# A change to a kernel

A Trainium2 kernel in raw Bass. Each change is traced through the code before it is run; then its result is given, and at the end why.

## The inputs

From the reference program:

~~~python
kernel_name = 'mk_cond_seq_d1_seqx_r4_96e6b1'
~~~

The reference program's inputs, by name, type and shape:

~~~text
x: float32 [8, 512, 256]
cond_1024: float32 [8, 256]
L0_cond_Wc: float32 [256, 1536]
L0_cond_bc: float32 [1536]
L0_cond_Wq: float32 [256, 256]
L0_cond_bq: float32 [256]
L0_cond_Wk: float32 [256, 256]
L0_cond_bk: float32 [256]
L0_cond_Wv: float32 [256, 256]
L0_cond_bv: float32 [256]
L0_cond_Wo: float32 [256, 256]
L0_cond_bo: float32 [256]
L0_cond_W1: float32 [256, 1024]
L0_cond_b1: float32 [1024]
L0_cond_W2: float32 [1024, 256]
L0_cond_b2: float32 [256]
~~~

## The kernel

This version passes the check below. Parts that the changes do not touch are left out, as marked.

~~~python
from contextlib import ExitStack
import concourse.bass as bass
from concourse import mybir
F32 = mybir.dt.float32
F32R = mybir.dt.float32r
BF16 = mybir.dt.bfloat16
ALU = mybir.AluOpType
ACT = mybir.ActivationFunctionType
AXX = mybir.AxisListType.X
NB, S, H = 8, 512, 256
NH, DH = 16, 16
MLP = 4 * H
P = 128
KC = H // P
TT = S // P
JT = MLP // P
QPARTS = (0, 0, 1, 1, 0, 2)
KPARTS = (0, 1, 0, 1, 2, 0)
NSLOT = len(QPARTS)
MROW = NSLOT * DH
KROWS = MROW + 2
G = 4
NG = NH // G
STEPS = NG * TT
EPS = 1e-5
QK_BANKS = (4, 5, 2, 3)
C_BLOCKS = (1, 1) + (3,) * (STEPS - 3) + (4,)
TURN_BLOCKS, QK_BLOCKS, V_BLOCKS = (1, 1), (0, 1, 0, 1), (0, 1, 0, 1)
UP_BLOCKS, DOWN_BLOCKS = (1, 1, 1), (2, 2, 2, 2, 2, 0, 0, 0)
assert sum(map(sum, (C_BLOCKS, TURN_BLOCKS, QK_BLOCKS, V_BLOCKS, UP_BLOCKS, DOWN_BLOCKS))) == NH * TT
HALF, EXTRA = NH * TT // 2, 7
OLD_BLOCKS = (5,) * 5 + (0,) * (STEPS - 5)
NEW_BLOCKS = (0,) * 5 + (4,) * (STEPS - 5)
OLD_TURN = 4
assert HALF + EXTRA + sum(OLD_BLOCKS) == NH * TT and OLD_TURN < STEPS // 2
WO_AT, LN2_AT, TURN_AT = 2, 5, 5
HB, HR = 2, 3
SH1, SC1, G1, SH2, SC2, G2 = range(6)
def dit_block(nc, x, c, Wc, bc, Wq, bq, Wk, bk, Wv, bv, Wo, bo, W1, b1, W2, b2, out,
              c6_scr, parts_scr, y_scr, r_scr):
    with ExitStack() as ctx:
        def sb(name, shape, dt=F32):
            return ctx.enter_context(nc.sbuf_tensor(name, shape, dt))
        def sem(name):
            return ctx.enter_context(nc.semaphore(name))
        ps = ctx.enter_context(nc.psum_tensor("ps", [P, 8, 512], F32))
# ... lines 47 to 58 left out
        mod = sb("mod", [P, 12, NB])
        xa = sb("xa", [P, TT, H])
        xn = [xa, sb("xn2", [P, TT, H])]
        stats = [sb(f"stats{n}", [P, TT, 6]) for n in (1, 2)]
        mv = [sb(f"mv{n}", [P, TT, 2]) for n in (1, 2)]
# ... lines 64 to 78 left out
        prob = sb("prob", [P, 2, G, S])
# ... lines 80 to 114 left out
        part_h = sem("part_h")
        rest_done = sem("rest_done")
        part_m = sem("part_m")
        part_l = sem("part_l")
        parts_written = [sem(f"parts_written_{n}") for n in "qk"]
        stack_loaded = sem("stack_loaded")
# ... lines 121 to 156 left out
        def schedule(step, engine):
            for i in (-2, -1, 0, 1):
                step(i, i % 2)
            with engine.Fori(2, 5, 2) as i:
                step(i, 0)
                step(i + 1, 1)
            for i in (6, 7, 8):
                step(i, i % 2)
        def runs(i, lag):
            return not isinstance(i, int) or 0 <= i + lag < NB
        def later(i, lag, n):
            return not isinstance(i, int) or i + lag >= n
        def final(b):
            return isinstance(b, int) and b == NB - 1
        def z_of(n, b):
            return rb if n == 1 and final(b) else z[n]
        def zh_of(n, b):
            return zh[0] if final(b) else zh[n]
        def zl_of(n, b):
            return zl[0] if final(b) else zl[n]
        def xn_of(n, b):
            return xd if n == 1 and final(b) else xn[n]
        def x1_of(b):
            return xa if final(b) else x1
        def c_blocks(i, s):
            return (OLD_BLOCKS[s], NEW_BLOCKS[s]) if isinstance(i, int) and i == 0 else (0, C_BLOCKS[s])
        def tail_blocks(i):
            new = NEW_BLOCKS if isinstance(i, int) and i == 0 else C_BLOCKS
            return NH * TT - sum(map(sum, (new, TURN_BLOCKS, QK_BLOCKS, V_BLOCKS)))
        def early(i):
            return isinstance(i, int) and i < 0
        block = ctx.enter_context(nc.Block())
        @block.sync
        def _(sp):
            sp.dma_start(stage[0:NB, 1, 0:H], c).then_inc(c_loaded, 16)
            for k in range(KC):
                sp.dma_start(wc_half[k], Wc[k * P:(k + 1) * P, :]).then_inc(wc_loaded, 16)
            sp.dma_start(xa[:], x[0].rearrange("(t p) f -> p t f", p=P)).then_inc(xa_loaded, 16)
            sp.dma_start(stage[0:NB, 1, 256:256 + 6 * H], bc.rearrange("(o f) -> o f", o=1).broadcast_to([NB, 6 * H]))\
                .then_inc(bc_loaded, 16)
            for n, w in enumerate((Wq, Wk, Wv, Wo)):
                sp.dma_start(stage[:, 0, n * 512:(n + 1) * 512].rearrange("p (c f) -> p c f", c=KC),
                             w.rearrange("(c p) f -> p c f", p=P)).then_inc(wqkvo_loaded, 16)
            at = 0
            for b, rows in ((bq, KC), (bk, KC), (bv, KC), (b1, JT)):
                sp.dma_start(stage[at:at + rows, 1, 1792:1920], b.rearrange("(c p) -> c p", p=P)).then_inc(bias_loaded, 16)
                at += rows
            sp.dma_start(mlp_stage[:, 0:2048].rearrange("p (c f) -> p c f", c=KC), W1.rearrange("(c p) f -> p c f", p=P))\
                .then_inc(wmlp_loaded, 16)
            sp.dma_start(mlp_stage[:, 2048:4096].rearrange("p (c f) -> p c f", c=JT), W2.rearrange("(c p) f -> p c f", p=P))\
                .then_inc(wmlp_loaded, 16)
            for d, b in ((bo_b, bo), (b2_b, b2)):
                sp.dma_start(d[:], b.rearrange("(o f) -> o f", o=1).broadcast_to([P, H])).then_inc(wmlp_loaded, 16)
            sp.wait_ge(prep_dve, 4)
            sp.dma_start(c6_scr[:], stage[0:NB, 1, 256:256 + 6 * H]).then_inc(c6_written, 16)
            def step(i, par):
                if runs(i, 2) and later(i, 2, 1) and not early(i) or early(i) and not later(i, 2, 1):
                    b = i + 3 if early(i) else i + 2
                    sp.wait_ge(tp_done[0], b)
                    sp.dma_start(xa[:], x[bass.ds(b, 1)].rearrange("o (t p) f -> p (o t) f", p=P)).then_inc(xa_loaded, 16)
                if runs(i, 0):
                    if later(i, 0, 1):
                        sp.wait_ge(x1_done, i)
                    sp.dma_start(xd[:], x[bass.ds(i, 1)].rearrange("o (t p) f -> p (o t) f", p=P)).then_inc(xd_loaded, 16)
                    sp.dma_start(ga[:], c6_scr[bass.ds(i, 1), G1 * H:(G1 + 1) * H].broadcast_to([P, H])).then_inc(ga_loaded, 16)
                if runs(i, -1):
                    if later(i, -1, 1):
                        sp.wait_ge(o_gated, i - 1)
                    sp.dma_start(gm[:], c6_scr[bass.ds(i - 1, 1), G2 * H:(G2 + 1) * H].broadcast_to([P, H])).then_inc(gm_loaded, 16)
                def load_maxima(first, last, loaded):
                    for n in range(2):
                        sp.dma_start(qst[1 - par][MROW + n:MROW + n + 1, first:last, :],
                                     mrow[0:last - first, n, :]).then_inc(loaded, 16)
                if runs(i, 0) and not later(i, 0, 1):
                    sp.wait_ge(mrow_done, 2)
                    for n in range(2):
                        sp.dma_start(qst[par][MROW + n:MROW + n + 1, NH // 2:NH, :], mrow[0:NH // 2, n, :]).then_inc(m_loaded, 16)
                if runs(i, 0):
                    for g in range(NG):
                        sp.wait_ge(y_evac, NG * i + g + 1)
                        sp.dma_start(y_scr[G * g:G * (g + 1)].rearrange("h r s -> (h r) s"), ysb[:, g % 2, :]).then_inc(y_written[g % 2], 16)
                    for n in range(2):
                        sp.wait_ge(y_written[n], 32 * i + 32)
                    sp.dma_start(den, y_scr[:, DH, :].rearrange("h (a s) -> h a s", s=NH * S // P)).then_inc(den_loaded, 16)
                    sp.wait_ge(xg_done, i + 1)
                    for k in range(KC):
                        sp.dma_start(yc[:, k, :], y_scr[8 * k:8 * k + 8, 0:DH, :]).then_inc(yc_loaded, 16)
                def write_parts(b, j):
                    sp.wait_ge(part_l, 4 * b + j + 1)
                    m = j % 2
                    sp.dma_start(parts_scr[j // 2, :, m * P:(m + 1) * P, :].rearrange("n p s -> p n s"),
                                 parts[:, j, :, :]).then_inc(parts_written[j // 2], 16)
                def load_stack(b, w):
                    sp.wait_ge(parts_written[w], 32 * b + 32)
                    for slot in range(NSLOT):
                        stk, which = (qst, QPARTS) if w == 0 else (kst, KPARTS)
                        sp.dma_start(stk[par][slot * DH:(slot + 1) * DH, :, :],
                                     parts_scr[w, which[slot]].rearrange("(h d) s -> d h s", d=DH)).then_inc(stack_loaded, 16)
                if early(i) and later(i, 2, 1):
                    sp.wait_ge(stack_loaded, 192)
                if runs(i, 2):
                    write_parts(i + 2, 0)
                    write_parts(i + 2, 1)
                if runs(i, 0):
                    sp.wait_ge(rec_done, i + 1)
                    sp.dma_start(r_scr.rearrange("h (a s) -> (h a) s", s=NH * S // P), rec).then_inc(r_written, 16)
                if runs(i, 2):
                    write_parts(i + 2, 2)
                    write_parts(i + 2, 3)
                if runs(i, 0):
                    sp.wait_ge(r_written, 16 * i + 16)
                    for k in range(KC):
                        sp.dma_start(rb[:, k, :], r_scr[8 * k:8 * k + 8].unsqueeze(1).broadcast_to([8, DH, S])).then_inc(rb_loaded, 16)
                if runs(i, 2):
                    if early(i) and later(i, 2, 1):
                        sp.wait_ge(c6_written, 16)
                        sp.wait_ge(prep_pe, 4)
                        sp.wait_ge(w_split, 2)
                    load_stack(i + 2, 0)
                    if early(i) and later(i, 2, 1):
                        sp.wait_ge(const_set, 6)
                    load_stack(i + 2, 1)
                if early(i) and runs(i, 1):
                    sp.wait_ge(half_rows, 2)
                    load_maxima(0, NH // 2, half_loaded)
                elif runs(i, 1):
                    sp.wait_ge(mrow_done, 2 * i + 4)
                    load_maxima(0, NH, m_loaded)
                if runs(i, -1):
                    sp.wait_ge(o_done, i)
                    sp.dma_start(out[bass.ds(i - 1, 1)].rearrange("o (t p) f -> p (o t) f", p=P), osb[:]).then_inc(out_written, 16)
            schedule(step, sp)
            sp.wait_ge(out_written, 16 * NB)
        @block.gpsimd
        def _(pool):
            pool.memset(ident[:], 0.0).then_inc(ident_set, 1)
            pool.wait_ge(ident_set, 1)
            pool.affine_select(out=ident[:], in_=ident[:], compare_op=ALU.not_equal, fill=1.0, base=0,
                               pattern=[[-1, P]], channel_multiplier=1).then_inc(ident_set, 1)
            pool.memset(warm[:], 0.0).then_inc(warm_set, 1)
            pool.memset(mhalf[:], -0.5).then_inc(const_set, 1)
            pool.wait_ge(const_set, 1)
            pool.memset(kst[0][MROW:KROWS, :, :], -1.0).then_inc(const_set, 1)
            pool.wait_ge(const_set, 2)
            pool.memset(vaug[1][:, :, :, DH:], 1.0).then_inc(const_set, 1)
            pool.wait_ge(const_set, 3)
            def mlp_weights():
                pool.wait_ge(w_split, 4)
                pool.tensor_tensor(w1[1][:].rearrange("p c f -> p (c f)"), mlp_stage[:, 0:2048],
                                   w1[0][:].rearrange("p c f -> p (c f)").bitcast(F32), ALU.subtract).then_inc(const_set, 1)
                pool.tensor_tensor(w2[1][:].rearrange("p c f -> p (c f)"), mlp_stage[:, 2048:4096],
                                   w2[0][:].rearrange("p c f -> p (c f)").bitcast(F32), ALU.subtract).then_inc(const_set, 1)
                pool.wait_ge(const_set, 6)
                pool.memset(kst[1][MROW:KROWS, :, :], -1.0).then_inc(const_set, 1)
            def norm(n, b):
                pool.wait_ge(stat_done[n], 3 * b + 3)
                pool.tensor_tensor(rstd[n][:], vare[n][:], mhalf[:], ALU.pow).then_inc(rstd_done[n], 1)
            def z_lo(n, b):
                pool.wait_ge(zh_done[n], 2 * b + 2)
                pool.tensor_tensor(zl[n][:], z[n][:], zh[n][:].bitcast(F32), ALU.subtract).then_inc(zl_done[n], 1)
            def step(i, par):
                if runs(i, -1) and not final(i - 1):
                    norm(1, i - 1)
                if runs(i, 2):
                    norm(0, i + 2)
                if early(i) and not later(i, 2, 1):
                    pool.wait_ge(prep_pe, 2)
                    pool.memset(vaug[0][:, :, :, DH:], 1.0).then_inc(const_set, 1)
                def add_b2():
                    pool.wait_ge(gm_loaded, 16 * i)
                    pool.wait_ge(yh_done, i)
                    pool.wait_ge(yl_done, i)
                    pool.tensor_tensor(gbias, gm[:], b2_b[:], ALU.mult).then_inc(gb2_done, 1)
                    pool.wait_ge(gb2_done, i)
                    pool.wait_ge(xn_done[1], i)
                    pool.tensor_tensor(x1_of(i - 1)[:], x1_of(i - 1)[:], gbias.unsqueeze(1).broadcast_to([P, TT, H]),
                                       ALU.add).then_inc(x1g_done, 1)
                if runs(i, -1) and not final(i - 1):
                    add_b2()
                if runs(i, 0):
                    pool.wait_ge(ga_loaded, 16 * i + 16)
                    if later(i, 0, 1):
                        pool.wait_ge(x1g_done, i)
                    pool.tensor_tensor(gbias, ga[:], bo_b[:], ALU.mult).then_inc(gbo_done, 1)
                    pool.wait_ge(gbo_done, i + 1)
                    pool.wait_ge(xd_loaded, 16 * i + 16)
                    pool.tensor_tensor(xd[:], xd[:], gbias.unsqueeze(1).broadcast_to([P, TT, H]), ALU.add).then_inc(xg_done, 1)
                if runs(i, 2):
                    b = i + 2
                    for j in range(4):
                        if j == 2 and runs(i, -1):
                            z_lo(1, i - 1)
                        pool.wait_ge(part_m, 4 * b + j + 1)
                        pool.tensor_tensor(parts[:, j, 2, :], rest[:, j % 2, :], parts[:, j, 1, :], ALU.subtract).then_inc(part_l, 1)
                    if early(i) and later(i, 2, 1):
                        mlp_weights()
                if runs(i, -1):
                    b = i - 1
                    for j in range(JT):
                        pool.wait_ge(hh_done, JT * b + j + 1)
                        pool.tensor_tensor(hl[:, j % HR, :], hb[:, j % HB, :], hh[:, j % HR, :].bitcast(F32), ALU.subtract).then_inc(hl_done, 1)
                        if final(i) and j == LN2_AT:
                            norm(1, i)
                        if final(b) and j == JT // 2:
                            add_b2()
            schedule(step, pool)
        @block.scalar
        def _(act):
            act.wait_ge(warm_set, 1)
            act.wait_ge(prep_pe, 1)
            act.activation(z[0][:, 0, 0:KC * NB], ps[:, 0, 0:KC * NB], ACT.Exp, scale=-1.0).then_inc(prep_act, 1)
            def load_table(func):
                act.activation(warm[:, 1:2], warm[:, 0:1], func)
            def modulate(n, b, banks, shift, scale):
                act.wait_ge(tp_done[n], b + 1)
                if n == 1 and later(b, 3, 3) and (not isinstance(b, int) or b + 3 < NB):
                    act.wait_ge(zl_done[0], b + 4)
                if n == 0 and later(b, -4, 0):
                    act.wait_ge(hl_done, JT * (b - 3))
                if n == 1 and final(b):
                    act.wait_ge(yn_done, NB)
                elif n == 1 and later(b, -1, 0):
                    act.wait_ge(hl_done, JT * b)
                if n == 0 and later(b, 0, 1):
                    act.wait_ge(zl_done[0], b)
                for k in range(KC):
                    act.activation(z_of(n, b)[:, k, :], ps[:, banks + k, :], ACT.Identity, bias=mod[:, 2 * shift + k, bass.ds(b, 1)],
                                   scale=mod[:, 2 * scale + k, bass.ds(b, 1)]).then_inc(z_done[n], 1)
            def evacuate_y(b, g):
                act.wait_ge(pv_done, STEPS * b + TT * g + TT)
                if g >= 2:
                    act.wait_ge(y_written[g % 2], 32 * b + 16)
                elif later(b, 0, 1):
                    act.wait_ge(yn_done, b)
                act.activation(ysb[:, g % 2, :], ps[:, 4 + g % 2, :], ACT.Copy).then_inc(y_evac, 1)
            def step(i, par):
                if runs(i, 0):
                    for w in range(2):
                        act.wait_ge(parts_written[w], 32 * (i + 2) if runs(i, 1) else 32 * NB)
                    for s in range(STEPS):
                        for p in range(2):
                            act.wait_ge(st_done, 32 * i + 2 * s + p + 1)
                            if s >= 2:
                                act.wait_ge(pv_done, STEPS * i + s - 1)
                            elif later(i, 0, 1):
                                act.wait_ge(pv_done, STEPS * i)
                            act.activation(prob[:, s % 2, 2 * p:2 * p + 2, :], ps[:, 2 * p:2 * p + 2, :], ACT.Exp,
                                           scale=1.0 / DH).then_inc(exp_done, 1)
                        if s >= 5 and s % TT == 1:
                            evacuate_y(i, s // TT - 1)
                if runs(i, 2):
                    if not later(i, 2, 1):
                        act.wait_ge(prep_dve, 7)
                    modulate(0, i + 2, 2, SH1, SC1)
                if runs(i, 0):
                    evacuate_y(i, NG - 1)
                if runs(i, -1) and not final(i - 1):
                    modulate(1, i - 1, 0, SH2, SC2)
                if runs(i, 2):
                    b = i + 2
                    for j in range(4):
                        act.wait_ge(qk_done, 4 * b + j + 1)
                        if j % 2 == 0 and later(i, 2, 1) and not runs(i, 0):
                            act.wait_ge(parts_written[j // 2], 32 * b)
                        act.activation(parts[:, j, 0, :], ps[:, QK_BANKS[j], :], ACT.Identity,
                                       bias=bqk[:, j // 2, j % 2:j % 2 + 1]).then_inc(part_h, 1)
                    for n in range(2):
                        act.wait_ge(v_done, 2 * b + n + 1)
                        act.activation(vaug[par][:, 2 * n:2 * n + 2, :, 0:DH],
                                       ps[:, 4 + n, :].rearrange("p (t h d) -> p t h d", t=2, d=DH), ACT.Copy).then_inc(vaug_done, 1)
                if early(i) and not later(i, 2, 1):
                    act.wait_ge(wmlp_loaded, 64)
                    act.activation(w1[0][:].rearrange("p c f -> p (c f)"), mlp_stage[:, 0:2048], ACT.Copy).then_inc(w_split, 1)
                    act.activation(w2[0][:].rearrange("p c f -> p (c f)"), mlp_stage[:, 2048:4096], ACT.Copy).then_inc(w_split, 1)
                if runs(i, -1):
                    b = i - 1
                    if not final(b):
                        load_table(ACT.Gelu)
                    for j in range(JT):
                        act.wait_ge(w1_done, JT * b + j + 1)
                        if j >= HB or final(b):
                            act.wait_ge(hl_done, JT * b + j - HB + 1)
                        else:
                            act.wait_ge(zl_done[1], i)
                        act.activation(hb[:, j % HB, :], ps[:, 4 + j % 2, :], ACT.Gelu, bias=b1_t[:, j:j + 1]).then_inc(gelu_done, 1)
                    if runs(i, 1):
                        load_table(ACT.Exp)
                    if final(i):
                        modulate(1, i, 6, SH2, SC2)
            schedule(step, act)
        @block.tensor
        def _(pe):
            def three(out_, ah, al, bh, bl, start, stop=True):
                for n, (a, b) in enumerate(((ah, bh), (ah, bl), (al, bh))):
                    m = pe.matmul(out_, a, b, start=start and n == 0, stop=stop and n == 2, skip_group_check=True)
                return m
            pe.wait_ge(ident_set, 2)
            pe.wait_ge(c_loaded, 16)
            for k in range(KC):
                m = pe.transpose(ps[:, 0, k * NB:(k + 1) * NB], stage[0:NB, 1, k * P:(k + 1) * P], ident[0:NB, 0:NB])
            m.then_inc(prep_pe, 1)
            pe.wait_ge(prep_dve, 3)
            pe.wait_ge(wc_loaded, 16 * KC)
            for n in range(3):
                for k in range(KC):
                    m = pe.matmul(ps[0:NB, 1 + n, :], z[0][:, 1, k * NB:(k + 1) * NB], wc_half[k][:, n * 512:(n + 1) * 512],
                                  start=k == 0, stop=k == KC - 1)
            m.then_inc(prep_pe, 1)
            pe.wait_ge(prep_dve, 4)
            for n in range(12):
                m = pe.transpose(ps[:, 4, n * NB:(n + 1) * NB], stage[0:NB, 1, 256 + n * P:256 + (n + 1) * P], ident[0:NB, 0:NB])
            m.then_inc(prep_pe, 1)
            pe.wait_ge(bias_loaded, 64)
            nb = 3 * KC + JT
            pe.transpose(ps[:, 5, 0:nb], stage[0:nb, 1, 1792:1920], ident[0:nb, 0:nb]).then_inc(prep_pe, 1)
            def transposes(n, b, bank):
                pe.wait_ge(xn_done[n], b + 1)
                for k in range(KC):
                    for t in range(TT):
                        m = pe.transpose(ps[:, bank + k, t * P:(t + 1) * P], xn_of(n, b)[:, t, k * P:(k + 1) * P], ident[:])
                m.then_inc(tp_done[n], 1)
            block_at = [0]
            def scores(i, par, blocks, banks=(6, 7)):
                for _ in range(blocks if runs(i, 1) else 0):
# ... lines 481 to 483 left out
                    if n >= len(banks):
                        pe.wait_ge(max_done, 64 * (i + 1) + n - len(banks) + 1)
                    elif n == 0:
                        pe.wait_ge(stack_loaded, 192 * (i + 2))
                        if later(i, 1, 1):
# ... lines 489 to 491 left out
            def turn_maxima(i, first=0, last=NH, turned=mt_done, bank=6):
                if runs(i, 1):
                    pe.wait_ge(max_done, 64 * (i + 1) + TT * last)
                    if bank == 4:
                        pe.wait_ge(vaug_done, 4)
                    for t in range(TT):
                        m = pe.transpose(ps[0:last - first, bank, t * P:(t + 1) * P], mx[:, t, first:last], ident[:])
                    m.then_inc(turned, 1)
            def pv(b, par, s):
                g, kt = s // TT, s % TT
                pe.wait_ge(exp_done, 32 * b + 2 * s + 2)
                if kt == 0:
                    if g >= 2:
                        pe.wait_ge(y_evac, NG * b + g - 1)
                    elif later(b, 0, 1):
                        pe.wait_ge(x1_gated, b)
                for q in range(G):
                    m = pe.matmul(ps[32 * q:32 * q + 32, 4 + g % 2, :], vaug[par][:, kt, G * g + q, :], prob[:, s % 2, q, :],
                                  start=kt == 0, stop=kt == TT - 1, skip_group_check=True)
                m.then_inc(pv_done, 1)
            def transposed_scores(b, par, s, p):
                g, kt = s // TT, s % TT
                for q in (2 * p, 2 * p + 1):
                    m = pe.matmul(ps[:, q, :], kst[par][0:KROWS, G * g + q, kt * P:(kt + 1) * P],
                                  qst[par][0:KROWS, G * g + q, :], start=True, stop=True)
                m.then_inc(st_done, 1)
            def first_transposed(b, par):
                if later(b, 0, 1):
                    pe.wait_ge(m_loaded, 32 * (b + 1))
                else:
                    pe.wait_ge(half_loaded, 32)
                pe.wait_ge(part_l, 4 * (b + 2) if runs(b, 1) else 4 * NB)
                if later(b, 0, 2):
                    pe.wait_ge(o_gated, b - 1)
                for p in range(2):
                    transposed_scores(b, par, 0, p)
            def step(i, par):
                has_b, has_c, has_a, has_mlp = runs(i, 1), runs(i, 0), runs(i, 2), runs(i, -1)
                others = (lambda n: 0) if early(i) else (lambda n: n)
                if has_c:
                    if not later(i, 0, 1):
# ... lines 533 to 537 left out
                        def between(first, last):
                            scores(i - 1, 1 - par, min(last, old) - first)
                            scores(i, par, min(last, old + new) - max(first, old))
# ... lines 541 to 552 left out
                    pe.wait_ge(exp_done, 32 * (i + 1))
                if has_a:
                    if later(i, 2, 1) and not has_c:
                        pe.wait_ge(rest_done, 4 * (i + 2))
# ... lines 557 to 562 left out
                scores(i, par, others(TURN_BLOCKS[1]))
                if has_a:
                    b = i + 2
                    if not later(i, 2, 1):
# ... lines 567 to 615 left out
                if has_mlp:
                    b = i - 1
                    def up(j):
                        if j >= 2:
                            pe.wait_ge(gelu_done, JT * b + j - 1)
                        else:
                            if j == 0:
                                pe.wait_ge(zh_done[1], 2 * i)
                            if final(b):
                                pe.wait_ge(gelu_done, JT * b)
                            elif has_a:
                                pe.wait_ge(vaug_done, 2 * (i + 3) + j - 1)
                            else:
# ... lines 629 to 638 left out
                    def down(j):
                        pe.wait_ge(hl_done, JT * b + j + 1)
                        if j == 0:
                            pe.wait_ge(rest_done, 4 * (i + 3) if has_a else 4 * NB)
                            if final(b):
                                pe.wait_ge(o_gated, b)
                        for t in range(TT):
                            f = slice(t * P, (t + 1) * P)
                            m = three(ps[:, t, 0:H], hh[:, j % HR, f], hl[:, j % HR, f], w2[0][:, j, :], w2[1][:, j, :],
                                      j == 0, j == JT - 1)
                        m.then_inc(w2_done, 1)
                    for j in range(3):
                        up(j)
                        scores(i, par, UP_BLOCKS[j])
                    for j in range(JT):
                        down(j)
                        scores(i, par, DOWN_BLOCKS[j])
                        if j == 5:
                            turn_maxima(i)
                        if j + 3 < JT:
                            up(j + 3)
                        if final(i) and j == WO_AT:
                            wo_products(6)
                        if final(i) and j == TURN_AT:
                            pe.wait_ge(x1_gated, NB)
                            transposes(1, i, 6)
                elif early(i):
                    scores(i, par, HALF + 2, (6, 7, 0, 1))
                    turn_maxima(i, 0, NH // 2, half_turned, 4)
                    scores(i, par, EXTRA - 2)
                else:
                    scores(i, par, tail_blocks(i))
                    turn_maxima(i)
                if has_c and not final(i):
                    if has_mlp:
                        pe.wait_ge(gelu_done, JT * i)
                    elif has_a:
                        pe.wait_ge(vaug_done, 2 * (i + 3))
                    wo_products(4)
            schedule(step, pe)
        @block.vector
        def _(dve):
            dve.wait_ge(prep_act, 1)
            e = z[0][:, 0, 0:KC * NB]
            dve.tensor_scalar(e, e, 1.0, None, ALU.add).then_inc(prep_dve, 1)
            dve.wait_ge(prep_dve, 1)
            dve.reciprocal(z[0][:, 0, 64:64 + KC * NB], e).then_inc(prep_dve, 1)
            dve.wait_ge(prep_dve, 2)
            dve.tensor_tensor(z[0][:, 1, 0:KC * NB], ps[:, 0, 0:KC * NB], z[0][:, 0, 64:64 + KC * NB], ALU.mult).then_inc(prep_dve, 1)
            def statistics(n, b, src, t):
                if t == 0:
                    if later(b, 0, 1):
                        dve.wait_ge(xn_done[n], b)
                    if n == 1:
                        dve.wait_ge(x1_done, b + 1)
                    else:
                        dve.wait_ge(xa_loaded, 16 * (b + 1))
                m = dve.bn_stats(stats[n][:, t, :], src[:, t, :])
                if t == TT - 1:
                    m.then_inc(stat_done[n], 1)
            def variance(n, b):
                dve.wait_ge(stat_done[n], 3 * b + 1)
                dve.memset(vare[n][:], EPS)
                for t in range(TT):
                    m = dve.bn_aggr(mv[n][:, t, :], stats[n][:, t, :])
                m.then_inc(stat_done[n], 1)
                dve.wait_ge(stat_done[n], 3 * b + 2)
                dve.tensor_tensor(vare[n][:], mv[n][:, :, 1], vare[n][:], ALU.add).then_inc(stat_done[n], 1)
            def normalise(n, b, src, t):
                if t == 0:
                    dve.wait_ge(rstd_done[n], b + 1)
                    if n == 1 and later(b, 0, 1) and not final(b):
                        dve.wait_ge(out_written, 16 * b)
                    dve.wait_ge(stat_done[n], 3 * b + 3)
                m = dve.tensor_scalar(xn_of(n, b)[:, t, :], src[:, t, :], mv[n][:, t, 0:1], rstd[n][:, t:t + 1],
                                      ALU.subtract, ALU.mult)
                if t == TT - 1:
                    m.then_inc(xn_done[n], 1)
            def norm_piece(n, b, src, k):
                if k < TT:
                    statistics(n, b, src, k)
                elif k == TT:
                    variance(n, b)
                elif k > TT:
                    normalise(n, b, src, k - TT - 1)
            for t in range(TT):
                statistics(0, 0, xa, t)
            variance(0, 0)
            dve.wait_ge(prep_pe, 2)
            dve.wait_ge(bc_loaded, 16)
            c6 = stage[0:NB, 1, 256:256 + 6 * H]
            dve.tensor_tensor(c6, ps[0:NB, 1:4, :].rearrange("p n f -> p (n f)"), c6, ALU.add).then_inc(prep_dve, 1)
            for t in range(TT):
                normalise(0, 0, xa, t)
            dve.wait_ge(prep_pe, 3)
            dve.tensor_copy(mod[:].rearrange("p n b -> p (n b)"), ps[:, 4, 0:12 * NB]).then_inc(prep_dve, 1)
            dve.wait_ge(prep_dve, 5)
            for n in (SC1, SC2):
                m = dve.tensor_scalar(mod[:, 2 * n:2 * n + 2, :], mod[:, 2 * n:2 * n + 2, :], 1.0, None, ALU.add)
            m.then_inc(prep_dve, 1)
            dve.wait_ge(wqkvo_loaded, 64)
            dve.tensor_copy(wqkvo[0][:].rearrange("p n c f -> p (n c f)"), stage[:, 0, :]).then_inc(w_split, 1)
            dve.wait_ge(w_split, 1)
            dve.tensor_tensor(wqkvo[1][:].rearrange("p n c f -> p (n c f)"), stage[:, 0, :],
                              wqkvo[0][:].rearrange("p n c f -> p (n c f)").bitcast(F32), ALU.subtract).then_inc(w_split, 1)
            dve.wait_ge(prep_pe, 4)
            dve.tensor_copy(bias_t[:], ps[:, 5, 0:3 * KC + JT]).then_inc(prep_dve, 1)
            dve.wait_ge(prep_dve, 7)
            block_at = [0]
            def row_max(i, blocks, banks=(6, 7)):
                if not runs(i, 1):
                    return
                for _ in range(blocks):
                    n = block_at[0]
                    block_at[0] = (n + 1) % (NH * TT)
                    if n == 0 and later(i, 1, 1):
                        dve.wait_ge(mt_done, i + 1)
                    dve.wait_ge(s_done, 64 * (i + 1) + n + 1)
                    h, t = n // TT, n % TT
                    dve.tensor_reduce(mx[:, t, h:h + 1], ps[:, banks[n % len(banks)], :], AXX, ALU.max).then_inc(max_done, 1)
            def z_hi(n, b):
                for k in range(KC):
                    dve.wait_ge(z_done[n], 2 * b + k + 1)
                    dve.tensor_copy(zh_of(n, b)[:, k, :], z_of(n, b)[:, k, :]).then_inc(zh_done[n], 1)
            def z_lo(n, b):
                dve.wait_ge(zh_done[n], 2 * (b + 1))
                dve.tensor_tensor(zl_of(n, b)[:], z_of(n, b)[:], zh_of(n, b)[:].bitcast(F32), ALU.subtract).then_inc(zl_done[n], 1)
            def maxima_rows(i, heads=NH, turned=mt_done, done=mrow_done, bank=6):
                if not runs(i, 1):
                    return
                if turned is mt_done:
                    dve.wait_ge(mt_done, i + 2)
                    if later(i, 1, 1):
                        dve.wait_ge(m_loaded, 32 * (i + 1))
                    else:
                        dve.wait_ge(half_loaded, 32)
                else:
                    dve.wait_ge(turned, 1)
                dve.tensor_copy(mrow[0:heads, 0, :], ps[0:heads, bank, :]).then_inc(done, 1)
                dve.wait_ge(done, 2 * (i + 1) + 1)
                dve.tensor_tensor(mrow[0:heads, 1, :], ps[0:heads, bank, :], mrow[0:heads, 0, :], ALU.subtract).then_inc(done, 1)
            def step(i, par):
                has_b, has_c, has_a, has_mlp = runs(i, 1), runs(i, 0), runs(i, 2), runs(i, -1)
                others = (lambda n: 0) if early(i) else (lambda n: n)
                ln2 = {2: (0, 1), 3: (2, 3), 4: (4,), 7: (5, 6), 8: (7, 8)}
                ln1 = {5: (0, 1), 6: (2, 3), 9: (4,), 12: (5, 6), 13: (7, 8)}
                for s in range(STEPS):
                    old, new = c_blocks(i, s)
                    for n in range(max(4, old)):
                        if has_c and n < old:
                            row_max(i - 1, 1)
                        elif has_c and n < old + new:
                            row_max(i, 1)
                        if n < 2:
                            if has_mlp and not final(i - 1):
                                for k in ln2.get(s, ())[n:n + 1]:
                                    norm_piece(1, i - 1, x1, k)
                            if has_a and later(i, 2, 1):
                                for k in ln1.get(s, ())[n:n + 1]:
                                    norm_piece(0, i + 2, xa, k)
                    if s == OLD_TURN and has_c and not later(i, 0, 1):
                        maxima_rows(i - 1, NH // 2)
                row_max(i, others(TURN_BLOCKS[0]))
                if has_a:
                    z_hi(0, i + 2)
                    z_lo(0, i + 2)
                row_max(i, others(TURN_BLOCKS[1]))
                if has_mlp and not final(i - 1):
                    z_hi(1, i - 1)
                    if not has_a:
                        z_lo(1, i - 1)
                def rest_of(b, j):
                    dve.wait_ge(part_h, 4 * b + j + 1)
                    if j >= 2:
                        dve.wait_ge(part_l, 4 * b + j - 1)
                    dve.scalar_tensor_tensor(out=rest[:, j % 2, :], in0=ps[:, QK_BANKS[j], :], scalar=bqk[:, j // 2, j % 2:j % 2 + 1],
                                             in1=parts[:, j, 0, :], op0=ALU.add, op1=ALU.subtract).then_inc(rest_done, 1)
                    dve.wait_ge(rest_done, 4 * b + j + 1)
                    dve.tensor_copy(parts[:, j, 1, :], rest[:, j % 2, :]).then_inc(part_m, 1)
                for j in range(4):
                    if j == 3:
                        row_max(i, others(QK_BLOCKS[3] + sum(V_BLOCKS[0:2])))
                    if has_a:
                        rest_of(i + 2, j)
                    if j == 3 and has_c:
                        dve.wait_ge(den_loaded, 16 * (i + 1))
                        dve.reciprocal(rec, den).then_inc(rec_done, 1)
                    if j < 3:
                        row_max(i, others(QK_BLOCKS[j]))
                row_max(i, others(sum(V_BLOCKS[2:4])))
                def y_norm(part):
                    if part == 0:
                        dve.wait_ge(yc_loaded, 32 * (i + 1))
                        dve.wait_ge(rb_loaded, 32 * (i + 1))
                        dve.tensor_tensor(yc[:], yc[:], rb[:], ALU.mult).then_inc(yn_done, 1)
                    if part == 1:
                        dve.wait_ge(v_done, 2 * (i + 3) if has_a else 2 * NB)
                        dve.wait_ge(yn_done, i + 1)
                        for k in range(KC):
                            m = dve.tensor_scalar(yh[:, k, :], yc[:, k, :], bv_t[:, k:k + 1], None, ALU.add)
                        m.then_inc(yh_done, 1)
                    if part == 2:
                        dve.wait_ge(yh_done, i + 1)
                        for k in range(KC):
                            m = dve.scalar_tensor_tensor(out=yl[:, k, :], in0=yc[:, k, :], scalar=bv_t[:, k:k + 1],
                                                         in1=yh[:, k, :].bitcast(F32), op0=ALU.add, op1=ALU.subtract)
                        m.then_inc(yl_done, 1)
                def residual(wo_out):
                    dve.wait_ge(wo_done, 2 * (i + 1))
                    dve.wait_ge(xg_done, i + 1)
                    if later(i, 0, 1) and not final(i):
                        dve.wait_ge(o_done, i)
                    dve.tensor_tensor(x1_of(i)[:], wo_out.rearrange("p n (t f) -> p (n t) f", t=2),
                                      ga[:].unsqueeze(1).broadcast_to([P, TT, H]), ALU.mult).then_inc(x1_gated, 1)
                    dve.wait_ge(x1_gated, i + 1)
                    dve.tensor_tensor(x1_of(i)[:], x1_of(i)[:], xd[:], ALU.add).then_inc(x1_done, 1)
                if has_mlp:
                    b = i - 1
                    row_max(i, UP_BLOCKS[0])
                    for j in range(JT):
                        dve.wait_ge(gelu_done, JT * b + j + 1)
                        if j >= HR:
                            dve.wait_ge(w2_done, JT * b + j - HR + 1)
                        elif later(i, -1, 1):
                            dve.wait_ge(w2_done, JT * b)
                        dve.tensor_copy(hh[:, j % HR, :], hb[:, j % HB, :]).then_inc(hh_done, 1)
                        if j + 1 < len(UP_BLOCKS):
                            row_max(i, UP_BLOCKS[j + 1])
                        elif j >= 2:
                            row_max(i, DOWN_BLOCKS[j - 2])
                        if j == JT - 1:
                            maxima_rows(i)
                        if j >= 5 and has_c and not final(i):
                            y_norm(j - 5)
                        if final(i) and j == WO_AT:
                            for part in range(3):
                                y_norm(part)
                        if final(i) and j == LN2_AT:
                            residual(ps[:, 6:8, :])
                            for t in range(TT):
                                statistics(1, i, xa, t)
                            variance(1, i)
                        if final(i) and j == LN2_AT + 1:
                            for t in range(TT):
                                normalise(1, i, xa, t)
                        if final(i) and j == JT - 1:
                            z_hi(1, i)
                            z_lo(1, i)
                    dve.wait_ge(w2_done, JT * i)
                    dve.tensor_tensor(osb[:], ps[:, 0:TT, 0:H], gm[:].unsqueeze(1).broadcast_to([P, TT, H]), ALU.mult).then_inc(o_gated, 1)
                    dve.wait_ge(o_gated, i)
                    dve.wait_ge(x1g_done, i)
                    dve.tensor_tensor(osb[:], osb[:], x1_of(b)[:], ALU.add).then_inc(o_done, 1)
                else:
                    if early(i):
                        row_max(i, HALF + 2, (6, 7, 0, 1))
                        maxima_rows(i, NH // 2, half_turned, half_rows, 4)
                        row_max(i, EXTRA - 2)
                    else:
                        row_max(i, tail_blocks(i))
                        maxima_rows(i)
                    if has_c:
                        for part in range(3):
                            y_norm(part)
                if has_c and not final(i):
                    residual(ps[:, 4:6, :])
            schedule(step, dve)
_INS = ["x", "cond_1024"] + ["L0_cond_" + n for n in ("Wc", "bc", "Wq", "bq", "Wk", "bk", "Wv", "bv", "Wo", "bo", "W1", "b1", "W2", "b2")]
def kernel(**inputs):
    import numpy as _np
    import concourse.bacc as _bacc
    from concourse import mybir as _mybir
    from concourse.bass_utils import run_bass_kernel_spmd as _run
    nc = _bacc.Bacc("TRN2", target_bir_lowering=False, num_devices=1)
    arrays, args = {}, []
    for name in _INS:
        a = _np.ascontiguousarray(inputs[name])
        arrays[f"in_{name}_dram"] = a
        args.append(nc.dram_tensor(f"in_{name}_dram", a.shape, _mybir.dt.from_np(a.dtype), kind="ExternalInput").ap())
    args.append(nc.dram_tensor("out_0_dram", (NB, S, H), _mybir.dt.float32, kind="ExternalOutput").ap())
    args.append(nc.dram_tensor("c6_scratch", (NB, 6 * H), _mybir.dt.float32).ap())
    args.append(nc.dram_tensor("parts_scratch", (2, 3, H, S), _mybir.dt.bfloat16).ap())
    args.append(nc.dram_tensor("y_scratch", (NH, 2 * DH, S), _mybir.dt.float32).ap())
    args.append(nc.dram_tensor("r_scratch", (NH, S), _mybir.dt.float32).ap())
    dit_block(nc, *args)
    r = _run(nc, [arrays], core_ids=[0])
    return r.results[0]["out_0_dram"]
~~~

## The check

Each version is built for the chip and then run in the instruction-level simulator with its race detector on. The run must end, and the outputs must be finite and agree with the reference within bounds. A version can fail by a data race, a semaphore race, a deadlock, NaN or inf, wrong values, a read of memory that it has not written, or a refusal by the build. The simulator fills memory that was never written with NaN and refuses most reads of bytes that still belong to an earlier tile.

## Change 1, to the kernel above

~~~diff
--- before.py
+++ after.py
@@ -317,11 +317,13 @@
             def step(i, par):
                 if runs(i, -1) and not final(i - 1):
                     norm(1, i - 1)
-                if runs(i, 2):
+                if runs(i, 2) and later(i, 2, 2):
                     norm(0, i + 2)
                 if early(i) and not later(i, 2, 1):
+                    norm(0, 0)
                     pool.wait_ge(prep_pe, 2)
                     pool.memset(vaug[0][:, :, :, DH:], 1.0).then_inc(const_set, 1)
+                    norm(0, 1)
                 def add_b2():
                     pool.wait_ge(gm_loaded, 16 * i)
                     pool.wait_ge(yh_done, i)
@@ -793,7 +795,7 @@
                             if has_mlp and not final(i - 1):
                                 for k in ln2.get(s, ())[n:n + 1]:
                                     norm_piece(1, i - 1, x1, k)
-                            if has_a and later(i, 2, 1):
+                            if has_a and later(i, 2, 2):
                                 for k in ln1.get(s, ())[n:n + 1]:
                                     norm_piece(0, i + 2, xa, k)
                     if s == OLD_TURN and has_c and not later(i, 0, 1):
@@ -802,6 +804,10 @@
                 if has_a:
                     z_hi(0, i + 2)
                     z_lo(0, i + 2)
+                if has_a and not later(i, 2, 1):
+                    for t in range(TT):
+                        statistics(0, 1, xa, t)
+                    variance(0, 1)
                 row_max(i, others(TURN_BLOCKS[1]))
                 if has_mlp and not final(i - 1):
                     z_hi(1, i - 1)
@@ -810,6 +816,8 @@
                 def rest_of(b, j):
                     dve.wait_ge(part_h, 4 * b + j + 1)
                     if j >= 2:
+                        dve.wait_ge(part_l, 4 * b + j - 1)
+                    elif early(i) and later(i, 2, 1):
                         dve.wait_ge(part_l, 4 * b + j - 1)
                     dve.scalar_tensor_tensor(out=rest[:, j % 2, :], in0=ps[:, QK_BANKS[j], :], scalar=bqk[:, j // 2, j % 2:j % 2 + 1],
                                              in1=parts[:, j, 0, :], op0=ALU.add, op1=ALU.subtract).then_inc(rest_done, 1)
@@ -826,6 +834,9 @@
                     if j < 3:
                         row_max(i, others(QK_BLOCKS[j]))
                 row_max(i, others(sum(V_BLOCKS[2:4])))
+                if has_a and not later(i, 2, 1):
+                    for t in range(TT):
+                        normalise(0, 1, xa, t)
                 def y_norm(part):
                     if part == 0:
                         dve.wait_ge(yc_loaded, 32 * (i + 1))
~~~

### Trace

1. The hunks, in order.
   - Pool `step`: `norm(0, i + 2)` is now guarded by `later(i, 2, 2)`. At i=-2, `norm(0, 0)` and `norm(0, 1)` stand around the `vaug[0]` memset. Touches `rstd[0]`, `vare[0]`, `stat_done[0]`, `rstd_done[0]`.
   - Vector, the `STEPS` loop: ln1 pieces only where `later(i, 2, 2)` holds.
   - Vector, after `z_lo(0, i + 2)` at i=-2: `statistics(0, 1)` and `variance(0, 1)`. Touches `stats[0]`, `mv[0]`, `vare[0]`, `xa`.
   - Vector `rest_of`: for i=-1 and j<2 a wait on `part_l`.
   - Vector, after the `rest_of` loop at i=-2: `normalise(0, 1, xa, t)`, in place in `xa`, increments `xn_done[0]`.

2. Each batch should be normalised once. Pool:
   - i=-2 gives `later(-2,2,2)`: 0>=2 false, but the explicit block runs b=0 and b=1.
   - i=-1 gives 1>=2 false, so nothing runs.
   - i=0 gives 2>=2 true, b=2. The symbolic trips return true (b=i+2), and 5 comes from trip i=4's second step as b=7. i=6 onwards has `runs(i, 2)` false.

   Vector has b=0 in the preamble, b=1 at i=-2, nothing at i=-1, and b=2 at i=0. Counts on both sides are `stat_done[0]` 3 per batch, `rstd_done[0]` and `xn_done[0]` 1 per batch. They agree.

3. Does the batch-1 data exist when `statistics(0, 1)` reads it? It waits `xn_done[0]`>=1 and `xa_loaded`>=32. On sync at i=-2, `early(i) and not later(i, 2, 1)` is true, so b=-2+3=1. It waits `tp_done[0]`>=1 and loads `x[1]` with +16. The first load gave 16, and Vector's `statistics(0, 0)` waited for it before `tp_done` could rise, so 32 means the full second load. The next overwrite, x[2], is issued at i=0 after `tp_done[0]`>=2, which needs `xn_done[0]`>=2. The buffer is safe on both ends.

4. Statistics buffers at b=1. `stats[0]` was last read by `bn_aggr` of b=0, whose completion is behind `stat_done[0]`>=3, waited in `normalise(0, 0)`. `mv[0]` and `rstd[0]` were last read by `normalise(0, 0)`, covered by `xn_done[0]`>=1. The `vare[0]` memset must follow Pool's pow of b=0, and Vector waited `rstd_done[0]`>=1 for that. Inside `variance(0, 1)` the waits are 4 and 5, and the final value is 6. The memset and `bn_aggr` write different tensors; the add waits for the last `bn_aggr` at 5, as the function did for other batches.

5. Pool's overwrite of `rstd[0]`: `norm(0, 1)` waits `stat_done[0]`>=6. That increment comes after Vector waited `xn_done[0]`>=1, so readers of b=0 values are finished. `mhalf` was set under `const_set` 1, already waited.

6. Could `norm(0, 1)` sitting ahead of the parts loop deadlock? It blocks Pool until `stat_done[0]` is 6.
   - Vector reaches this after `z_hi(0, 0)` and `z_lo(0, 0)`, which need `z_done[0]` from scalar.
   - Scalar needs `prep_dve` 7 and `tp_done[0]` 1. Sync's load needs only the same `tp_done[0]`, after `prep_dve` 4.
   - On Vector, `part_l` is first needed by `rest_of(0, 2)`, later than `variance`.

   Pool's `vaug[0]` memset precedes the wait, and it needs only `prep_pe` 2. Some tensor lines of i=-2 (within 567 to 615) are left out, so their waits cannot be read; the b=0 transposes are not printed. No printed engine before `tp_done[0]`=1 waits for a later Pool increment.

7. `normalise(0, 1)` waits `rstd_done[0]`>=2 and `stat_done[0]`>=6. Pool produces the former before its parts loop, and `rest_of(0, 0..3)` in between uses `part_l` 1 and 2, which Pool reaches after `norm(0, 1)`. No cycle. It reads and writes `xa` elementwise at the same addresses. `bn_stats` of `xa` was complete at `stat_done` 4.

8. What did the old position order that the new one does not? Formerly Vector's wait `rstd_done[0]`>=2 at i=-1 came from a Pool instruction behind the four batch-0 subtractions reading `rest`. Now `norm(0, 1)` precedes them. So `rest_of(1, 0)` writing `rest[:, 0]` could meet Pool still reading it for j=2 of batch 0. The added branch is taken at i=-1 (early, 1>=1), b=1: j=0 waits `part_l`>=4+0-1=3, j=1 waits >=4. The third `part_l` increment is j=2 (slot 0), the fourth is j=3 (slot 1). Exactly the last readers. For j=2,3 the waits are 5 and 6, as before.

9. At i=0, `rest_of(2, 0)` has no `part_l` wait: `early(0)` is false. There Pool runs `norm(0, 2)` at the head of its step, after all subtractions of batch 1, and Vector waits `rstd_done[0]`>=3 in `normalise(0, 2)` at s=12. The last readers, at `part_l` 8, are covered. Trips i=2..5 behave alike.

10. Other buffers that leaned on that edge at i=-1.
    - `parts[:, j, 1]` of batch 1 is written after `part_h`, whose scalar instruction waited `parts_written[j // 2]`>=32; sync issued those DMAs after `part_l`. The full count means the data moved, so Pool and the DMA are done with it.
    - `parts[:, j, 0]` has the same wait.
    - `vaug[0]` ones: `first_transposed(0)` waits `part_l`>=8, behind the memset in Pool's order and its later work; `pv` follows.
    - `zh[0]`, `zl[0]` have no Pool access in batch 0.

11. Does an earlier `xn_done[0]`=2 let the tensor engine transpose into banks 2 and 3 while Vector reads them for `rest_of(0, 2)` and `(0, 3)`? The Trainium skill's PSUM page makes overlapping engines in one bank and quadrant an error. The increment follows those reads in Vector's strict FIFO, and the tensor side has `pe.wait_ge(rest_done, 4 * (i + 2))`=4 at i=-1 before lines 557 to 562. Even if the transposes sat elsewhere, `rest_of(0, 3)` itself waits `rest_done`>=4 before its `tensor_copy`, ahead of `normalise`. Scalar's read of those banks preceded `part_h`. Closed.

12. At i=0, `statistics(0, 2)` waits `xn_done[0]`>=2 and `xa_loaded`>=48; `vare[0]` is free since `rstd_done[0]`>=2 was waited. Every changed semaphore still has one incrementing engine. Operands are the old functions with b=1, so legality is unchanged.

13. Weighing: no step ended in a fault. The riskiest access is Vector's write of `rest[:, 0]` in `rest_of(1, 0)` against Pool's batch-0 subtraction, closed by `dve.wait_ge(part_l, 4 * b + j - 1)` in the new branch. What remains uncertain is the omitted declarations and tensor lines. The forecast is a pass.

Verdict before the run: it passes the check (chance of passing: 90 in 100).

### Result

The version passed the check.

## Why change 1 passed

A near version failed with a data race:

~~~text
RaceCondition: Single-core race (core 0)
WRITE(prob) without proper synchronization with prior op READ(prob) which is Pool instruction #17, but this WRITE is only synchronized with Pool instructions through #16.
Prior Instruction I-548 :  PL TensorTensor wait:S[part_m]>=3 out=[dt.bfloat16@prob_set+4096:[[8192, 128], [1, 512]]] in=[dt.float32@prob_set+3072:[[4096, 128], [1, 512]], dt.bfloat16@prob_set+3584:[[8192, 128], [1, 512]]] op=AluOpType.subtract  update:S[part_l]++1
[cut]
~~~

From that version to this one:

~~~diff
--- before.py
+++ after.py
@@ -818,4 +818,6 @@
                     if j >= 2:
                         dve.wait_ge(part_l, 4 * b + j - 1)
+                    elif early(i) and later(i, 2, 1):
+                        dve.wait_ge(part_l, 4 * b + j - 1)
                     dve.scalar_tensor_tensor(out=rest[:, j % 2, :], in0=ps[:, QK_BANKS[j], :], scalar=bqk[:, j // 2, j % 2:j % 2 + 1],
                                              in1=parts[:, j, 0, :], op0=ALU.add, op1=ALU.subtract).then_inc(rest_done, 1)
~~~

The fragile place is `rest`, shared by Pool and Vector. Before the change, Vector at i=-1 waited `rstd_done[0]` >= 2 in `normalise`. Pool's `norm(0, 1)` stood after the four batch-0 subtractions, so that wait also covered their reads. Now `norm(0, 1)` runs before them and Vector takes the wait at i=-2, so it covers none.

Without the new branch, Vector's newest knowledge of those subtractions is `part_l` >= 2, from `rest_of(0, 3)`. The near version's message fits. The prior Pool read waits `S[part_m]>=3`, which is j=2 of batch 0. It reads float32 at offset 3072 in `prob_set`, or byte 12288, just past the 12288 bytes of `parts`, so this is slot 0 of `rest`. Its output offset, 4096, is (2*3+2)*512. The unnamed write is likely `rest_of(1, 0)`, the next writer of that slot.

The added `elif early(i) and later(i, 2, 1)` holds only at i=-1. It waits `part_l` >= 3 for j=0 and >= 4 for j=1, exactly the last readers of the two slots. From i=0 on, `norm(0, i + 2)` is again behind the previous batch's subtractions, and `normalise` waits for it.

The deciding rule is that a wait covers only what precedes the awaited increment. The code's order gives it and the message confirms it.

The trace in hindsight. The forecast was right. Step 8 decided it: it found the edge lost by moving `norm(0, 1)`, named `rest_of(1, 0)` against the j=2 subtraction, and recounted the waits as 3 and 4. The near version's race confirms that reader and slot. Step 9 rightly explains why i=0 needs no such branch. Step 6 left the tensor lines of i=-2 unread, and step 11 used the printed `rest_done` wait beside left-out lines. The pass settles in the simulator that those lines bring no deadlock and no race that the check reports; nothing here was run on a chip.

To carry over. When an instruction is moved earlier on one engine, list the accesses it used to follow and check whether another engine's wait on its semaphore was also protecting a reused buffer such as `rest`. Then count the replacement wait for each slot's last reader.
